# A change to a kernel

A Trainium2 kernel in raw Bass. Each change is traced through the code before it is run; then its result is given, and at the end why.

## The inputs

The reference program's inputs, by name, type and shape:

~~~text
L0_attn_x: float32 [2, 1024, 128]
L0_attn_w_down_q: float32 [64, 128]
L0_attn_w_down_kv: float32 [64, 128]
L0_attn_w_up_q: float32 [1024, 64]
L0_attn_w_up_k: float32 [1024, 64]
L0_attn_w_up_v: float32 [1024, 64]
L0_attn_w_out: float32 [128, 1024]
L0_attn_ln_scale: float32 [128]
L0_attn_ln_bias: float32 [128]
L0_ffn_gate_w: float32 [128, 8]
L0_ffn_gate_b: float32 [8]
L0_ffn_w1: float32 [8, 128, 512]
L0_ffn_b1: float32 [8, 512]
L0_ffn_w2: float32 [8, 512, 128]
L0_ffn_b2: float32 [8, 128]
L0_c: float32 [2, 128]
L0_wmod: float32 [128, 768]
~~~

## The kernel

This version passes the check below. Parts that the changes do not touch are left out, as marked.

~~~python
from contextlib import ExitStack
import numpy as np
import concourse.bass as bass
from concourse import mybir
ALU = mybir.AluOpType
ACT = mybir.ActivationFunctionType
AX = mybir.AxisListType
F32 = mybir.dt.float32
F32R = mybir.dt.float32r
I32 = mybir.dt.int32
P = 128
B, S, D = 2, 1024, 128
H, DH, LAT = 16, 64, 64
NT = B * S // P
TB = S // P
HP = H // 2
NPAIR = B * HP
HALF = 512
NSTEP = 2 * TB
E, F = 8, 512
NSL = 24
EPS = 1e-5
SCALE = 0.125
def ge(eng, sem, value):
    if not (isinstance(value, int) and value <= 0):
        eng.wait_ge(sem, value)
def ge_all(eng, *waits):
    for _, v in waits:
        if not isinstance(v, int):
            eng.compute_val(v)
    for sem, v in waits:
        ge(eng, sem, v)
def build(nc, t, out, dbg=None):
    ctx = ExitStack()
    with ctx:
        def sb(name, shape, dt=F32):
            return ctx.enter_context(nc.sbuf_tensor(name, shape, dt))
        def pb(name, shape=(P, HALF), dt=F32):
            return ctx.enter_context(nc.psum_tensor(name, list(shape), dt))
        def sem(name):
            return ctx.enter_context(nc.semaphore(name))
# ... lines 42 to 62 left out
        cos_sb = sb("cos_sb", [P, S])
        sin_sb = sb("sin_sb", [P, S])
        wqk = sb("wqk", [P, 2, P])
        us = sb("us", [P, 2, S])
        vs = sb("vs", [P, 2, S])
        xh = sb("xh", [P, 2, S], F32R)
# ... lines 69 to 82 left out
        rd_dram = nc.dram_tensor("rd_dram", [2, 2, HALF], F32, kind="Internal").ap()
        o_dram = nc.dram_tensor("o_dram", [NPAIR, P, S], F32, kind="Internal").ap()
# ... lines 85 to 115 left out
        xs_dram = nc.dram_tensor("xs_dram", [NSL * P, D], F32, kind="Internal").ap()
        ys_dram = nc.dram_tensor("ys_dram", [NSL * P, D], F32, kind="Internal").ap()
# ... lines 118 to 120 left out
        ps_x = pb("ps_x")
        names = ("init modps modsb silu crep bst mvr std rstd xn h0r hnx trp tre cps cev lps lev c "
                 "dve pool scores exp pv add maxps maxr nm u uev den denev rcp mul oev rope gps gev yps yev ytp ybk h2x h2tp h2te lgp lgx ex2 pre rtd cnt xwx sc ga xtp xte hps hev_a hev_d yo yoe fin"
                 ).split()
        s = {n: sem("s_" + n) for n in names}
        d_in, d_in2, d_in3 = sem("d_in"), sem("d_in2"), sem("d_in3")
        d_w = sem("d_w")
        d_cv = sem("d_cv")
        d_swap = [sem("d_swap0"), sem("d_swap1")]
        d_pq = [sem("d_pq0"), sem("d_pq1")]
        d_p2 = [sem("d_p20"), sem("d_p21")]
        d_m = [sem("d_m0"), sem("d_m1")]
        d_d1 = sem("d_d1")
# ... lines 134 to 143 left out
        def n_score(p, st, h):
            return 32 * p + 2 * st + h + 1
        def n_add(p, st, h):
            half, kt = divmod(st, TB)
            return 28 * p + 14 * half + 2 * (max(kt, 1) - 1) + h + 1
        def step_before(p, st, n):
            st -= n
            if st < 0:
                p, st = p - 1, st + NSTEP
            return None if isinstance(p, int) and p < 0 else (p, st)
        def pairs(eng, body):
            body(0, 0)
            with eng.Fori(1, NPAIR - 3, 2) as p:
                body(p, 1)
                body(p + 1, 0)
            for q in range(NPAIR - 3, NPAIR):
                body(q, q % 2)
        def last(p):
            return isinstance(p, int) and p >= NPAIR - 1
        def last2(p):
            return isinstance(p, int) and p >= NPAIR - 2
        MAXN = [0, 0, 0, 0, 3, 3, 3, 3, 4, 3, 3, 3, 3, 4, 0, 0]
        @block.tensor
        def _(pe):
            pe.wait_ge(s["crep"], 1)
            pe.wait_ge(d_in3, 80)
            for b in range(B):
                for n in range(2):
                    nc.tensor.matmul(ps_s[2 * b + n][:, 0:3 * D], c_rep[:, b, :], wmod_sb[:, n * 3 * D:(n + 1) * 3 * D],
                                     start=True, stop=True).then_inc(s["modps"], 1)
            pe.wait_ge(d_vo, 32)
            for n in range(2):
                for j in range(4):
                    for h in range(2):
# ... lines 178 to 189 left out
            for g in range(4):
                pe.wait_ge(s["tre"], g + 1)
                nc.tensor.matmul(ps_s[g][:], wd_sb[:], hT[:, g * HALF:(g + 1) * HALF],
                                 start=True, stop=True).then_inc(s["cps"], 1)
            pe.wait_ge(s["gev"], 2)
            for g in range(2):
                for n in range(8):
                    k = 8 * g + n
                    ins = nc.tensor.matmul(ps_m[g][:, n * LAT:(n + 1) * LAT], hT[:, k * P:(k + 1) * P],
                                           wd_sb[:, LAT:2 * LAT], start=True, stop=True)
                ins.then_inc(s["lps"], 1)
            def up(q, j):
                h, half = divmod(j, 2)
                if j == 0:
                    ge(pe, s["denev"], 2 * q - 3)
                ge(pe, s["uev"], 4 * q + j)
                if j == 0:
                    pe.wait_ge(d_w, 64 * (q + 1))
                nc.tensor.matmul(ps_x[:], wqk[:, h, :], cT[:, bass.ds((q // HP) * S + half * HALF, HALF)],
                                 start=True, stop=True).then_inc(s["u"], 1)
            def maxima(q, par, n):
                h, r = divmod(n, 16)
                qt, kh = divmod(r, 2)
                if r == 0:
                    pe.wait_ge(d_pq[h], 64 * (q + 1))
                ge(pe, s["maxr"], 32 * q + n - 1)
                qs = qq[:, par, h, :].rearrange("p (m t) -> p t m", t=TB)
                nc.tensor.matmul(ps_m[n % 2][:], qs[:, qt, :], kk[:, par, h, kh * HALF:(kh + 1) * HALF],
                                 start=True, stop=True).then_inc(s["maxps"], 1)
            def score(p, par, st, h):
                half, kt = divmod(st, TB)
                if st == 0:
                    pe.wait_ge(d_p2[h], 32 * (p + 1))
                before = step_before(p, st, 2)
                if before:
                    ge(pe, s["exp"], n_score(*before, h))
                bank = ps_s[2 * (st % 2) + h]
                nc.tensor.matmul(bank[:], kk[:, par, h, kt * P:(kt + 1) * P], qq[:, par, h, half * HALF:(half + 1) * HALF],
                                 start=True, stop=False)
                if st == 0:
                    pe.wait_ge(d_m[h], 16 * (p + 1))
                nc.tensor.matmul(bank[:], k2[0:65, par, h, kt * P:(kt + 1) * P], q2[0:65, par, h, half * HALF:(half + 1) * HALF],
                                 start=False, stop=True).then_inc(s["scores"], 1)
            def pv(p, par, st):
                half, kt = divmod(st, TB)
                if st == 0:
                    pe.wait_ge(d_cv, 16 * (p + 1))
                if kt == 0:
                    ge(pe, s["oev"], 2 * p + half)
                for h in range(2):
                    pe.wait_ge(s["exp"], n_score(p, st, h))
                    ins = nc.tensor.matmul(ps_o[64 * h:64 * h + 64, :], cv[:, par, kt, :], probs[:, st % 4, h, :],
                                           start=(kt == 0), stop=(kt == TB - 1))
                ins.then_inc(s["pv"], 1)
            def denominators(p, half):
                pe.wait_ge(s["add"], n_add(p, TB * half + TB - 1, 1))
                for h in range(2):
                    ins = nc.tensor.matmul(ps_x[32 * h:32 * h + 32, :], ones[:], acc[:, half, h, :], start=True, stop=True)
                ins.then_inc(s["den"], 1)
            for j in range(4):
                if j == 0:
                    pe.wait_ge(s["cev"], 4)
                up(0, j)
            for n in range(32):
                maxima(0, 0, n)
            for j in range(4):
                up(1, j)
            def pair(p, par):
                for st in range(NSTEP):
                    score(p, par, st, 0)
                    score(p, par, st, 1)
                    if not last(p):
                        for n in range(sum(MAXN[:st]), sum(MAXN[:st + 1])):
                            maxima(p + 1, 1 - par, n)
                    if st > 0:
                        pv(p, par, st - 1)
                    if st == 2 and not (isinstance(p, int) and p == 0):
                        pe.wait_ge(s["uev"], 4 * (p + 2) if not last(p) else 4 * NPAIR)
                        denominators(p - 1, 1)
                    if st == 10:
                        if isinstance(p, int) and p == 0:
                            pe.wait_ge(s["uev"], 8)
                        else:
                            pe.wait_ge(s["denev"], 2 * p)
                        denominators(p, 0)
                    if st in (11, 12, 13) and not last2(p):
                        up(p + 2, st - 11)
                if not last2(p):
                    up(p + 2, 3)
                pv(p, par, NSTEP - 1)
            pairs(pe, pair)
            pe.wait_ge(s["denev"], 2 * NPAIR - 1)
            denominators(NPAIR - 1, 1)
            def project(g):
                pe.wait_ge(d_on[g % 2], 16 * (g // 2 + 1))
                for j in range(HP):
                    ins = nc.tensor.matmul(ps_s[g % 2][:], g_all[:, j, :], on[g % 2][:, j, :],
                                           start=(j == 0), stop=(j == HP - 1))
                ins.then_inc(s["yps"], 1)
            def attn_back(g):
                pe.wait_ge(s["yev"], g + 1)
                if g >= 2:
                    pe.wait_ge(s["ybk"], g - 1)
                for n in range(4):
                    ins = nc.tensor.transpose(ps_s[2 + g % 2][:, n * P:(n + 1) * P], aT[:, g % 2, n * P:(n + 1) * P], ident[:])
                ins.then_inc(s["ytp"], 1)
            def logits(g):
# ... lines 297 to 307 left out
                ins.then_inc(s["lgp"], 1)
            pe.wait_ge(s["oev"], 2 * NPAIR)
            for g in range(5):
                if g < 4:
# ... lines 312 to 318 left out
            def slots_T(k, n):
                ge(pe, s["xte"], k - 1)
                nc.tensor.transpose(ps_m[n % 2][:, 0:P], xs[:, k, :], ident[:]).then_inc(s["xtp"], 1)
            pe.wait_ge(d_xs, 16)
            def up_e(k, n):
                pe.wait_ge(s["xte"], k + 1)
                pe.wait_ge(d_wp[n], 12 * (k - n) + 48)
                ge(pe, s["hev_a"], k - 1)
                ge(pe, s["hev_d"], k - 1)
                for c in range(4):
                    ins = nc.tensor.matmul(ps_s[n % 2 + (c & 2)][:, c * P:(c + 1) * P], w1_sb[n][:, c * P:(c + 1) * P], xT[n % 2],
                                           start=True, stop=True)
                ins.then_inc(s["hps"], 1)
            def down_e(k, n):
                pe.wait_ge(s["hev_a"], k + 1)
                pe.wait_ge(s["hev_d"], k + 1)
                ge(pe, s["yoe"], k - 1)
                for c in range(4):
                    ins = nc.tensor.matmul((ps_o, ps_x)[n % 2][:, 0:D], hid[n % 2][:, c * P:(c + 1) * P],
                                           w2_sb[n][:, c * P:(c + 1) * P], start=(c == 0), stop=(c == 3))
                ins.then_inc(s["yo"], 1)
# ... lines 340 to 346 left out
        def _(act):
            act.wait_ge(d_in, 16)
            nc.scalar.activation(c_e[:, 0, :], c_col[:], ACT.Exp, scale=-1.0).then_inc(s["silu"], 1)
            for n in range(4):
                act.wait_ge(s["modps"], n + 1)
                dst = mod[:, n // 2, 3 * (n % 2):3 * (n % 2) + 3, :].rearrange("p a d -> p (a d)")
                nc.scalar.copy(dst, ps_s[n][:, 0:3 * D]).then_inc(s["modsb"], 1)
            for n in range(2):
                act.wait_ge(s["gps"], n + 1)
                nc.scalar.copy(g_all[:, 4 * n:4 * n + 4, :].rearrange("p j d -> p (j d)"), ps_m[n][:]).then_inc(s["gev"], 1)
            for r in range(2):
                act.wait_ge(s["std"], r + 1)
                nc.scalar.activation(sd[:, 1, :], sd[:, 0, :], ACT.Sqrt).then_inc(s["rstd"], 1)
            act.wait_ge(d_in3, 80)
            for g in range(4):
                act.wait_ge(s["trp"], g + 1)
                nc.scalar.activation(hT[:, g * HALF:(g + 1) * HALF], ps_s[g % 4][:], ACT.Identity,
                                     bias=lns[:, 1:2], scale=lns[:, 0:1]).then_inc(s["tre"], 1)
            for g in range(4):
                act.wait_ge(s["cps"], g + 1)
                nc.scalar.copy(cT[:, g * HALF:(g + 1) * HALF], ps_s[g][:]).then_inc(s["cev"], 1)
            def up_out(q, j):
                h, half = divmod(j, 2)
                act.wait_ge(s["u"], 4 * q + j + 1)
                if half == 0:
                    ge(act, d_swap[h], 64 * q)
                    ge(act, s["rope"], 5 * (2 * q - 2 + h) + 5)
                nc.scalar.copy(us[:, h, half * HALF:(half + 1) * HALF], ps_x[:]).then_inc(s["uev"], 1)
            def expo(p, st, h):
                act.wait_ge(s["scores"], n_score(p, st, h))
                before = step_before(p, st, 4)
                if before:
                    bp, bst_ = before
                    if h == 0:
                        act.wait_ge(s["pv"], 16 * bp + bst_ + 1)
                    act.wait_ge(s["add"], n_add(bp, bst_, h))
                nc.scalar.activation(probs[:, st % 4, h, :], ps_s[2 * (st % 2) + h][:], ACT.Exp,
                                     scale=SCALE).then_inc(s["exp"], 1)
            def o_out(p, half):
                act.wait_ge(s["pv"], 16 * p + 8 * half + 8)
                ge(act, d_sp[half], 16 * p)
                nc.scalar.copy(ou[:, half, :], ps_o[:]).then_inc(s["oev"], 1)
            act.wait_ge(s["gps"], 2)
            for q in range(2):
                for j in range(4):
                    up_out(q, j)
            def pair(p, par):
                for st in range(NSTEP):
                    expo(p, st, 0)
                    expo(p, st, 1)
                    if st == 8:
                        o_out(p, 0)
                    if st in (12, 13, 14) and not last2(p):
                        up_out(p + 2, st - 12)
                if not last2(p):
                    up_out(p + 2, 3)
                o_out(p, 1)
            pairs(act, pair)
            for g in range(-1, 4):
                if g < 3:
                    n = g + 1
                    act.wait_ge(s["yps"], n + 1)
                    if n >= 2:
                        act.wait_ge(s["ytp"], n - 1)
                    nc.scalar.copy(aT[:, n % 2, :], ps_s[n % 2][:]).then_inc(s["yev"], 1)
                if g >= 0:
                    act.wait_ge(s["std"], 3 + g)
                    nc.scalar.activation(sd[:, 1, 4 * g:4 * g + 4], sd[:, 0, 4 * g:4 * g + 4], ACT.Sqrt).then_inc(s["rstd"], 1)
                    act.wait_ge(s["h2tp"], g + 1)
                    nc.scalar.copy(h2T[:, g * HALF:(g + 1) * HALF], ps_m[g % 2][:]).then_inc(s["h2te"], 1)
            act.wait_ge(s["lgx"], 1)
            nc.scalar.activation(rt[:, 1, :, :], rt[:, 0, :, :], ACT.Exp).then_inc(s["ex2"], 1)
            for k in range(NSL):
                n = k % 4
                act.wait_ge(s["xtp"], k + 1)
                ge(act, s["hps"], k - 1)
                nc.scalar.copy(xT[n % 2], ps_m[n % 2][:, 0:P]).then_inc(s["xte"], 1)
                act.wait_ge(s["hps"], k + 1)
                ge(act, s["yo"], k - 1)
                for c in range(2):
                    ins = nc.scalar.activation(hid[n % 2][:, c * P:(c + 1) * P], ps_s[n % 2][:, c * P:(c + 1) * P], ACT.Relu,
# ... lines 428 to 430 left out
        def _(pool):
            nc.gpsimd.memset(ident[:], 0.0).then_inc(s["pool"], 1)
            pool.wait_ge(s["pool"], 1)
            nc.gpsimd.affine_select(out=ident[:], in_=ident[:], compare_op=ALU.not_equal, fill=1.0, base=0,
                                    pattern=[[-1, P]], channel_multiplier=1).then_inc(s["init"], 1)
            nc.gpsimd.memset(ones_sq[:], 1.0)
            nc.gpsimd.memset(zero[:], 0.0).then_inc(s["pool"], 1)
            pool.wait_ge(s["pool"], 2)
            nc.gpsimd.affine_select(out=tri[:], in_=ones_sq[:], compare_op=ALU.is_gt, fill=0.0, base=0,
                                    pattern=[[1, P]], channel_multiplier=-1)
            nc.gpsimd.iota(rev[:], [[-1, E]], base=E, channel_multiplier=0, allow_small_or_imprecise_dtypes=True)
            nc.gpsimd.iota(thr[:], [[P, NT]], base=0, channel_multiplier=0, allow_small_or_imprecise_dtypes=True)
            nc.gpsimd.iota(tix[:], [[1, NSL]], base=0, channel_multiplier=0,
                           allow_small_or_imprecise_dtypes=True).then_inc(s["init"], 1)
            def add(p, st, h):
                half, kt = divmod(st, TB)
                pool.wait_ge(s["exp"], n_score(p, st, h))
                if kt == 1:
                    first = probs[:, (st - 1) % 4, h, :]
                    ge(pool, s["den"], 2 * p + half - 1)
                else:
                    first = acc[:, half, h, :]
                    pool.wait_ge(s["add"], n_add(p, st, h) - 2)
                nc.gpsimd.tensor_tensor(acc[:, half, h, :], first, probs[:, st % 4, h, :], ALU.add).then_inc(s["add"], 1)
            def pair(p, par):
                for st in range(NSTEP):
                    if st % TB:
                        add(p, st, 0)
                        add(p, st, 1)
            pairs(pool, pair)
            pool.wait_ge(s["xwx"], 1)
            pool.wait_ge(s["sc"], 1)
            pool.wait_ge(d_zero, 16 * NSL)
            for k in range(NT):
                nc.gpsimd.indirect_dma_start(out=xs_dram, out_offset=bass.IndirectOffsetOnAxis(ap=slot[:, k:k + 1], axis=0),
                                             in_=xw[:, k, :], in_offset=None).then_inc(d_sc, 16)
            for n in range(4):
                pool.wait_ge(d_ys[n], 16 * (NSL // 4))
            for k in range(NT):
                nc.gpsimd.indirect_dma_start(out=yg[:, k, :], out_offset=None, in_=ys_dram,
                                             in_offset=bass.IndirectOffsetOnAxis(ap=slot[:, k:k + 1], axis=0)).then_inc(d_yg, 16)
        @block.vector
        def _(dve):
            seq = [0]
            def then(ins):
                seq[0] += 1
                ins.then_inc(s["dve"], 1)
                dve.wait_ge(s["dve"], seq[0])
# ... lines 479 to 485 left out
            then(nc.vector.reciprocal(c_e[:, 2, :], c_e[:, 1, :]))
            then(nc.vector.tensor_tensor(c_e[:, 0, :], c_e[:, 2, :], c_col[:], ALU.mult))
            for b in range(B):
                ins = nc.vector.tensor_copy(c_rep[:, b, :], c_e[:, 0, b:b + 1].to_broadcast([P, P]))
            ins.then_inc(s["crep"], 1)
            def normalise(dst, src, arrived):
# ... lines 492 to 502 left out
                for k in range(NT):
                    ins = nc.vector.tensor_scalar(dst[:, k, :], src[:, k, :], mv[:, k, 0:1], sd[:, 0, k:k + 1],
                                                  ALU.subtract, ALU.mult)
                    if dst is hn:
                        ins.then_inc(s["hnx"], 1)
                return ins
            rounds = [0]
            def x_here(k):
                if k == 0:
                    dve.wait_ge(d_in2, 64)
# ... lines 513 to 515 left out
            for b in range(B):
                tb = slice(b * TB, (b + 1) * TB)
                then(nc.vector.tensor_tensor(h0[:, tb, :], h0[:, tb, :], mod[:, b, 1:2, :].to_broadcast([P, TB, D]), ALU.mult))
                then(nc.vector.tensor_tensor(h0[:, tb, :], h0[:, tb, :], mod[:, b, 0:1, :].to_broadcast([P, TB, D]), ALU.add))
            normalise(hn, h0, lambda k: None)
            for b in range(B):
                gates = mod[:, b, 2:6:3, :]
                then(nc.vector.tensor_scalar(g_tmp[:, b, :, :], gates, 0.0, 2.0, ALU.is_ge, ALU.mult))
                then(nc.vector.tensor_scalar(g_abs[:, b, :, :], gates, -1.0, 0.25, ALU.mult, ALU.max))
                then(nc.vector.tensor_tensor(gates, gates, g_abs[:, b, :, :], ALU.max))
                then(nc.vector.scalar_tensor_tensor(out=gates, in0=g_tmp[:, b, :, :], scalar=-1.0, in1=gates,
                                                    op0=ALU.add, op1=ALU.mult))
            for g in range(2):
                dve.wait_ge(s["lps"], g + 1)
                nc.vector.tensor_copy(c_all[:, 8 * g:8 * g + 8, :].rearrange("p a l -> p (a l)"),
                                      ps_m[g][:]).then_inc(s["lev"], 1)
            def rope(q, h):
                n = 5 * (2 * q + h)
                dve.wait_ge(s["uev"], 4 * q + 2 * h + 2)
                dve.wait_ge(d_swap[h], 64 * (q + 1))
                ge(dve, d_pq[h], 64 * q)
                ge(dve, d_p2[h], 32 * q)
                nc.vector.tensor_tensor(us[:, h, :], us[:, h, :], cos_sb[:], ALU.mult).then_inc(s["rope"], 1)
                nc.vector.tensor_tensor(vs[:, h, :], vs[:, h, :], sin_sb[:], ALU.mult).then_inc(s["rope"], 1)
                dve.wait_ge(s["rope"], n + 2)
                nc.vector.tensor_tensor(us[:, h, :], us[:, h, :], vs[:, h, :], ALU.add).then_inc(s["rope"], 1)
                dve.wait_ge(s["rope"], n + 3)
                nc.vector.tensor_copy(xh[:, h, :], us[:, h, :]).then_inc(s["rope"], 1)
                dve.wait_ge(s["rope"], n + 4)
                nc.vector.tensor_tensor(vs[:, h, :], us[:, h, :], xh[:, h, :].bitcast(F32), ALU.subtract).then_inc(s["rope"], 1)
            def reduce_max(q, n):
                h, r = divmod(n, 16)
                qt, kh = divmod(r, 2)
                dve.wait_ge(s["maxps"], 32 * q + n + 1)
                if r == 0:
                    ge(dve, s["nm"], 2 * q + h - 1)
                nc.vector.reduce_max(mx[:, h, kh, qt:qt + 1], ps_m[n % 2][:], AX.X).then_inc(s["maxr"], 1)
            def neg_max(q, h):
                dve.wait_ge(s["maxr"], 32 * q + 16 * (h + 1))
                ge(dve, d_m[h], 16 * q)
                nc.vector.tensor_reduce(nm[:, h, :], mx[:, h, :, :].rearrange("p k t -> p t k"), AX.X, ALU.max,
                                        negate=True).then_inc(s["nm"], 1)
            def den_out(p, half):
                dve.wait_ge(s["den"], 2 * p + half + 1)
                ge(dve, d_d1, 32 * (2 * p + half))
                nc.vector.tensor_copy(den[:], ps_x[0:64, :]).then_inc(s["denev"], 1)
            def recip(p, half):
                dve.wait_ge(d_d1, 32 * (2 * p + half + 1))
                nc.vector.reciprocal(rc[:, half, :, :], denc[:, half, :, :]).then_inc(s["rcp"], 1)
            def divide(p, half):
                dve.wait_ge(d_d3, 32 * (2 * p + half + 1))
                dve.wait_ge(s["oev"], 2 * p + half + 1)
                nc.vector.tensor_tensor(ou[:, half, :], ou[:, half, :], rr[:, half, :], ALU.mult).then_inc(s["mul"], 1)
            dve.wait_ge(d_in3, 80)
            rope(0, 0)
            rope(0, 1)
            for n in range(32):
                reduce_max(0, n)
                if n % 16 == 15:
                    neg_max(0, n // 16)
            rope(1, 0)
            def pair(p, par):
                if not last(p):
                    rope(p + 1, 1)
                first = isinstance(p, int) and p == 0
                for st in range(2, NSTEP):
                    if st == 2 and not first:
                        den_out(p - 1, 1)
                    if st == 11:
                        den_out(p, 0)
                    if not last(p):
                        for n in range(sum(MAXN[:st]), sum(MAXN[:st + 1])):
                            reduce_max(p + 1, n)
                            if n % 16 == 15:
                                neg_max(p + 1, n // 16)
                    if st == 5 and not first:
                        recip(p - 1, 1)
                    if st == 9 and not first:
                        divide(p - 1, 1)
                    if st == 13:
                        recip(p, 0)
                if not last2(p):
                    rope(p + 2, 0)
                divide(p, 0)
            pairs(dve, pair)
            den_out(NPAIR - 1, 1)
            recip(NPAIR - 1, 1)
            divide(NPAIR - 1, 1)
            def block_out(g):
                b = g // 2
                ts = slice(4 * g, 4 * g + 4)
                wide = lambda m: mod[:, b, m:m + 1, :].to_broadcast([P, 4, D])
                dve.wait_ge(s["ytp"], g + 1)
                a_ps = ps_s[2 + g % 2][:].rearrange("p (t d) -> p t d", d=D)
                ins = nc.vector.tensor_tensor(h0[:, ts, :], a_ps, h0[:, ts, :], ALU.add)
                ins.then_inc(s["ybk"], 1)
                dve.wait_ge(s["ybk"], g + 1)
                then(nc.vector.tensor_tensor(h0[:, ts, :], h0[:, ts, :], wide(2), ALU.mult))
                then(nc.vector.tensor_tensor(x_sb[:, ts, :], x_sb[:, ts, :], h0[:, ts, :], ALU.add))
                for k in range(4 * g, 4 * g + 4):
                    ins = nc.vector.bn_stats(bst[:, k, :], x_sb[:, k, :])
# ... lines 617 to 623 left out
                for k in range(4 * g, 4 * g + 4):
                    ins = nc.vector.tensor_scalar(h2[:, k, :], x_sb[:, k, :], mv[:, k, 0:1], sd[:, 0, k:k + 1],
                                                  ALU.subtract, ALU.mult)
                then(ins)
                then(nc.vector.tensor_tensor(h2[:, ts, :], h2[:, ts, :], wide(4), ALU.mult))
                nc.vector.tensor_tensor(h2[:, ts, :], h2[:, ts, :], wide(3), ALU.add).then_inc(s["h2x"], 1)
            for g in range(4):
                block_out(g)
# ... lines 632 to 636 left out
            V = nc.vector
            then(V.tensor_tensor(lg[:], ps_o[:, 0:NT * E].rearrange("p (t e) -> p t e", e=E), row(gb_sb[:]), ALU.add))
            then(V.reduce_max(rs[:, 0, :], lg[:], AX.X))
            V.tensor_tensor(rt[:, 0], lg[:], tok(0), ALU.subtract).then_inc(s["lgx"], 1)
            dve.wait_ge(s["ex2"], 1)
            then(V.reduce_sum(rs[:, 1, :], rt[:, 1], AX.X))
            then(V.reciprocal(rs[:, 2, :], rs[:, 1, :]))
            then(V.tensor_tensor(lg[:], rt[:, 1], tok(2), ALU.mult))
            then(V.reduce_max(rs[:, 3, :], lg[:], AX.X))
            then(V.tensor_tensor(rt[:, 2], lg[:], tok(3), ALU.is_equal))
            then(V.tensor_tensor(rt[:, 3], rt[:, 2], row(rev[:]), ALU.mult))
            then(V.reduce_max(rs[:, 4, :], rt[:, 3], AX.X))
            then(V.tensor_tensor(rt[:, 4], rt[:, 3], tok(4), ALU.is_equal))
            then(V.scalar_tensor_tensor(out=rt[:, 5], in0=rt[:, 4], scalar=-2.0, in1=lg[:], op0=ALU.mult, op1=ALU.add))
            then(V.reduce_max(rs[:, 5, :], rt[:, 5], AX.X))
            then(V.tensor_tensor(rt[:, 6], rt[:, 5], tok(5), ALU.is_equal))
# ... lines 653 to 698 left out
            for k in range(NSL):
# ... lines 700 to 702 left out
                for c in range(2, 4):
                    ins = V.tensor_scalar(hid[n % 2][:, c * P:(c + 1) * P], ps_s[2 + n % 2][:, c * P:(c + 1) * P],
                                          b1_sb[:, n, c:c + 1], 0.0, ALU.add, ALU.max)
                ins.then_inc(s["hev_d"], 1)
                dve.wait_ge(s["yo"], k + 1)
                ge(dve, d_ys[n], 16 * (k // 4))
                V.tensor_tensor(ys[:, n, :], (ps_o, ps_x)[n % 2][:, 0:D], b2_sb[:, n, :], ALU.add).then_inc(s["yoe"], 1)
            dve.wait_ge(d_yg, 16 * NT)
            for g in range(4):
                b = g // 2
                ts = slice(4 * g, 4 * g + 4)
                then(V.tensor_tensor(yg[:, ts, :], yg[:, ts, :], mod[:, b, 5:6, :].to_broadcast([P, 4, D]), ALU.mult))
                V.tensor_tensor(x_sb[:, ts, :], x_sb[:, ts, :], yg[:, ts, :], ALU.add).then_inc(s["fin"], 1)
        @block.sync
        def _(sp):
# ... lines 718 to 723 left out
            sp.dma_start(wd_sb[:], t["wd"]).then_inc(d_in3, 16)
            sp.dma_start(cos_sb[:], t["cos"]).then_inc(d_in3, 16)
            sp.dma_start(sin_sb[:], t["sin"]).then_inc(d_in3, 16)
            sp.dma_start(wuv_sb, t["wuv"]).then_inc(d_vo, 16)
            sp.dma_start(wo_sb, t["wo"]).then_inc(d_vo, 16)
            sp.dma_start(gw_sb[:], t["gate_w"]).then_inc(d_gw, 16)
            sp.dma_start(gb_sb[:], t["gate_b"].to_broadcast([P, E])).then_inc(d_gw, 16)
            def weights(q):
                ge_all(sp,
                       (s["u"], 4 * q),
                       (s["c"], 1))
                j = q % HP
                for h in range(2):
                    sp.dma_start(wqk[0:64, h, 0:64], t["wq"][j, h]).then_inc(d_w, 16)
                    sp.dma_start(wqk[64:128, h, 64:128], t["wk"][j, h]).then_inc(d_w, 16)
            def values(q, par):
                ge_all(sp,
                       (s["pv"], 16 * (q - 1)),
                       (s["lev"], 2))
                b = q // HP
                sp.dma_start(cv[:, par, :, :], c_all[:, bass.ds(b * TB, TB), :]).then_inc(d_cv, 16)
            def swap(q, h):
                ge_all(sp,
                       (s["uev"], 4 * q + 2 * h + 2),
                       (d_p2[h], 32 * q),
                       (d_pq[h], 64 * q))
                for a in range(4):
                    c = a ^ 1
                    sp.dma_start(vs[32 * a:32 * a + 32, h, :], us[32 * c:32 * c + 32, h, :]).then_inc(d_swap[h], 16)
            def place(q, par, h):
                ge_all(sp,
                       (s["rope"], 5 * (2 * q + h) + 5),
                       (s["scores"], 32 * (q - 1)))
                xf = xh[:, h, :].bitcast(F32)
                lo = vs[:, h, :]
                sp.dma_start(qq[0:64, par, h, :].bitcast(F32), xf[0:64, :]).then_inc(d_pq[h], 16)
                sp.dma_start(qq[64:128, par, h, :].bitcast(F32), xf[0:64, :]).then_inc(d_pq[h], 16)
                sp.dma_start(kk[0:64, par, h, :].bitcast(F32), xf[64:128, :]).then_inc(d_pq[h], 16)
                sp.dma_start(kk[64:128, par, h, :].bitcast(F32), lo[64:128, :]).then_inc(d_pq[h], 16)
                sp.dma_start(q2[0:64, par, h, :].bitcast(F32), lo[0:64, :]).then_inc(d_p2[h], 16)
                sp.dma_start(k2[0:64, par, h, :].bitcast(F32), xf[64:128, :]).then_inc(d_p2[h], 16)
            def max_row(q, par, h):
                ge_all(sp,
                       (s["nm"], 2 * q + h + 1),
                       (s["scores"], 32 * (q - 1)))
                sp.dma_start(q2[64:65, par, h, :].bitcast(F32), nm[:, h, :].bitcast(F32)).then_inc(d_m[h], 16)
            def den_cols(p, half):
                sp.wait_ge(s["denev"], 2 * p + half + 1)
                for h in range(2):
                    sp.dma_start(denc[:, half, h, :], den[32 * h:32 * h + 1, :]).then_inc(d_d1, 16)
            def inv_rows(p, half):
                sp.wait_ge(s["rcp"], 2 * p + half + 1)
                sp.dma_start(rd_dram[half].rearrange("h (p f) -> p h f", f=4), rc[:, half, :, :]).then_inc(d_d2, 16)
            def inv_spread(p, half):
                sp.wait_ge(d_d2, 16 * (2 * p + half + 1))
                for h in range(2):
                    sp.dma_start(rr[64 * h:64 * h + 64, half, :],
                                 rd_dram[half, h:h + 1, :].to_broadcast([64, HALF])).then_inc(d_d3, 16)
            def spill(p, half):
                ge_all(sp,
                       (s["mul"], 2 * p + half + 1),
                       (s["mul"], 1))
                sp.dma_start(o_dram[p, :, half * HALF:(half + 1) * HALF], ou[:, half, :]).then_inc(d_sp[half], 16)
            sp.wait_ge(s["c"], 1)
            weights(0)
            weights(1)
            sp.wait_ge(s["lev"], 2)
            values(0, 0)
            for h in range(2):
                swap(0, h)
            for h in range(2):
                place(0, 0, h)
            swap(1, 0)
            for h in range(2):
                max_row(0, 0, h)
            swap(1, 1)
            def pair(p, par):
                first = isinstance(p, int) and p == 0
                if not last(p):
                    place(p + 1, 1 - par, 0)
                    values(p + 1, 1 - par)
                if not last2(p):
                    weights(p + 2)
                if not last(p):
                    place(p + 1, 1 - par, 1)
                if not first:
                    den_cols(p - 1, 1)
                    inv_rows(p - 1, 1)
                    inv_spread(p - 1, 1)
                if not last(p):
                    max_row(p + 1, 1 - par, 0)
                if not first:
                    spill(p - 1, 1)
                den_cols(p, 0)
                if not last2(p):
                    swap(p + 2, 0)
                inv_rows(p, 0)
                if not last(p):
                    max_row(p + 1, 1 - par, 1)
                inv_spread(p, 0)
                if not last2(p):
                    swap(p + 2, 1)
                spill(p, 0)
            pairs(sp, pair)
            p = NPAIR - 1
            den_cols(p, 1)
            inv_rows(p, 1)
            inv_spread(p, 1)
            spill(p, 1)
            sp.wait_ge(s["init"], 2)
            for k in range(NSL):
                sp.dma_start(xs_dram[k * P:(k + 1) * P, :], zero[:]).then_inc(d_zero, 16)
            ge_all(sp,
                   (d_sp[0], 16 * NPAIR),
                   (d_sp[1], 16 * NPAIR))
            for g in range(4):
                b, half = divmod(g, 2)
                if g >= 2:
                    sp.wait_ge(s["yps"], g - 1)
                sp.dma_start(on[g % 2], o_dram[b * HP:(b + 1) * HP, :, half * HALF:(half + 1) * HALF].rearrange("j p n -> p j n")
                             ).then_inc(d_on[g % 2], 16)
            sp.wait_ge(s["sc"], 2)
# ... lines 846 to 859 left out
            for j in range(NSL - 4, NSL):
                sp.wait_ge(s["yoe"], j + 1)
                sp.dma_start(ys_dram[j * P:(j + 1) * P, :], ys[:, j % 4, :]).then_inc(d_ys[j % 4], 16)
            if out is not None:
                for g in range(4):
                    sp.wait_ge(s["fin"], g + 1)
# ... lines 866 to 868 left out
            if dbg:
                n = 0
                for name, src in (("o", o_dram), ("h0", h0), ("mod", mod), ("cT", cT), ("qq",qq),("kk",kk),("q2",q2),("k2",k2)):
                    if name in dbg:
                        a = src[:] if name != "o" else src
                        if name in ("qq","kk","q2","k2"): a = src[0:64].bitcast(F32)
                        sp.dma_start(dbg[name], a).then_inc(d_dbg, 16)
                        n += 16
                sp.wait_ge(d_dbg, n)
def tables():
    inv_freq = 1.0 / 10000.0 ** (np.arange(0, DH, 2, dtype=np.float32) / DH)
    freqs = np.outer(np.arange(S, dtype=np.float32), inv_freq)
    cos = np.concatenate([np.cos(freqs), np.cos(freqs)], -1)[:, ::2].T
    sin = np.concatenate([np.sin(freqs), np.sin(freqs)], -1)[:, ::2].T
    return (np.ascontiguousarray(np.concatenate([cos] * 4), dtype=np.float32),
            np.ascontiguousarray(np.concatenate([-sin, sin] * 2), dtype=np.float32))
def layout(i):
    def up(w):
        w = np.asarray(w).reshape(HP, 2, DH // 2, 2, LAT).transpose(0, 1, 4, 3, 2)
        return np.ascontiguousarray(w.reshape(HP, 2, LAT, DH))
# ... lines 889 to 906 left out
def kernel(**inputs):
    import concourse.bacc as bacc
    from concourse.bass_utils import run_bass_kernel_spmd
    nc = bacc.Bacc("TRN2", target_bir_lowering=False, num_devices=1)
    arrays = layout(inputs)
    aps = {n: nc.dram_tensor(f"in_{n}", a.shape, mybir.dt.from_np(a.dtype), kind="ExternalInput").ap()
           for n, a in arrays.items()}
    out = nc.dram_tensor("out_dram", [B * S, D], F32, kind="ExternalOutput").ap()
    build(nc, aps, out)
    r = run_bass_kernel_spmd(nc, [{f"in_{n}": a for n, a in arrays.items()}], core_ids=[0])
    return r.results[0]["out_dram"].reshape(B, S, D)
~~~

## The check

Each version is built for the chip and then run in the instruction-level simulator with its race detector on. The run must end, and the outputs must be finite and agree with the reference within bounds. A version can fail by a data race, a semaphore race, a deadlock, NaN or inf, wrong values, a read of memory that it has not written, or a refusal by the build. The simulator fills memory that was never written with NaN and refuses most reads of bytes that still belong to an earlier tile. The race detector takes semaphore waits and drains, with what follows from them, as order. Queue order serves between TensorE's matmuls and transposes, except in the row-tile case below; on another engine it does not order a compute instruction's write after an earlier compute instruction's read, whatever the distance. It also counts as data races, when nothing orders them, two engines on one PSUM bank and 32-partition quadrant, reads included; two matmuls from different row tiles of one tiling mode into one bank and quadrant; and two Pool instructions in which different Q7 cores both read or both write the same 16 partitions, the cores being counted from each operand's start partition. A wait on an engine's compute instruction covers its earlier compute instructions. Most reads of SBUF or PSUM bytes last written under another tensor's name are refused, padding included.

## Change 1, to the kernel above

~~~diff
--- before.py
+++ after.py
@@ -162,7 +162,8 @@
             return isinstance(p, int) and p >= NPAIR - 1
         def last2(p):
             return isinstance(p, int) and p >= NPAIR - 2
-        MAXN = [0, 0, 0, 0, 3, 3, 3, 3, 4, 3, 3, 3, 3, 4, 0, 0]
+        MAXN = [0, 0, 0, 2, 3, 3, 3, 3, 3, 3, 3, 3, 3, 3, 0, 0]
+        UP_STEPS = (6, 7, 8, 9)
         @block.tensor
         def _(pe):
             pe.wait_ge(s["crep"], 1)
@@ -201,7 +202,7 @@
             def up(q, j):
                 h, half = divmod(j, 2)
                 if j == 0:
-                    ge(pe, s["denev"], 2 * q - 3)
+                    ge(pe, s["denev"], 2 * q - 4)
                 ge(pe, s["uev"], 4 * q + j)
                 if j == 0:
                     pe.wait_ge(d_w, 64 * (q + 1))
@@ -255,29 +256,34 @@
             for j in range(4):
                 up(1, j)
             def pair(p, par):
+                first = isinstance(p, int) and p == 0
                 for st in range(NSTEP):
+                    todo = [] if last(p) else list(range(sum(MAXN[:st]), sum(MAXN[:st + 1])))
                     score(p, par, st, 0)
+                    for n in todo[:1]:
+                        maxima(p + 1, 1 - par, n)
                     score(p, par, st, 1)
-                    if not last(p):
-                        for n in range(sum(MAXN[:st]), sum(MAXN[:st + 1])):
-                            maxima(p + 1, 1 - par, n)
+                    for n in todo[1:2]:
+                        maxima(p + 1, 1 - par, n)
                     if st > 0:
                         pv(p, par, st - 1)
-                    if st == 2 and not (isinstance(p, int) and p == 0):
-                        pe.wait_ge(s["uev"], 4 * (p + 2) if not last(p) else 4 * NPAIR)
+                    elif not first:
+                        pv(p - 1, 1 - par, NSTEP - 1)
+                    for n in todo[2:]:
+                        maxima(p + 1, 1 - par, n)
+                    if st == 2 and not first:
+                        ge(pe, s["denev"], 2 * p - 1)
                         denominators(p - 1, 1)
+                    if st in UP_STEPS and not last2(p):
+                        up(p + 2, st - UP_STEPS[0])
                     if st == 10:
-                        if isinstance(p, int) and p == 0:
-                            pe.wait_ge(s["uev"], 8)
+                        if last2(p):
+                            pe.wait_ge(s["denev"], 2 * p)
                         else:
-                            pe.wait_ge(s["denev"], 2 * p)
+                            pe.wait_ge(s["uev"], 4 * (p + 3))
                         denominators(p, 0)
-                    if st in (11, 12, 13) and not last2(p):
-                        up(p + 2, st - 11)
-                if not last2(p):
-                    up(p + 2, 3)
-                pv(p, par, NSTEP - 1)
             pairs(pe, pair)
+            pv(NPAIR - 1, 1, NSTEP - 1)
             pe.wait_ge(s["denev"], 2 * NPAIR - 1)
             denominators(NPAIR - 1, 1)
             def project(g):
@@ -370,7 +376,7 @@
                 act.wait_ge(s["u"], 4 * q + j + 1)
                 if half == 0:
                     ge(act, d_swap[h], 64 * q)
-                    ge(act, s["rope"], 5 * (2 * q - 2 + h) + 5)
+                    ge(act, s["rope"], 10 * (2 * q - 2 + h) + 10)
                 nc.scalar.copy(us[:, h, half * HALF:(half + 1) * HALF], ps_x[:]).then_inc(s["uev"], 1)
             def expo(p, st, h):
                 act.wait_ge(s["scores"], n_score(p, st, h))
@@ -394,14 +400,14 @@
                 for st in range(NSTEP):
                     expo(p, st, 0)
                     expo(p, st, 1)
+                    if st == 0 and not (isinstance(p, int) and p == 0):
+                        o_out(p - 1, 1)
                     if st == 8:
                         o_out(p, 0)
-                    if st in (12, 13, 14) and not last2(p):
-                        up_out(p + 2, st - 12)
-                if not last2(p):
-                    up_out(p + 2, 3)
-                o_out(p, 1)
+                    if st in UP_STEPS and not last2(p):
+                        up_out(p + 2, st - UP_STEPS[0])
             pairs(act, pair)
+            o_out(NPAIR - 1, 1)
             for g in range(-1, 4):
                 if g < 3:
                     n = g + 1
@@ -529,20 +535,28 @@
                 dve.wait_ge(s["lps"], g + 1)
                 nc.vector.tensor_copy(c_all[:, 8 * g:8 * g + 8, :].rearrange("p a l -> p (a l)"),
                                       ps_m[g][:]).then_inc(s["lev"], 1)
-            def rope(q, h):
-                n = 5 * (2 * q + h)
-                dve.wait_ge(s["uev"], 4 * q + 2 * h + 2)
-                dve.wait_ge(d_swap[h], 64 * (q + 1))
-                ge(dve, d_pq[h], 64 * q)
-                ge(dve, d_p2[h], 32 * q)
-                nc.vector.tensor_tensor(us[:, h, :], us[:, h, :], cos_sb[:], ALU.mult).then_inc(s["rope"], 1)
-                nc.vector.tensor_tensor(vs[:, h, :], vs[:, h, :], sin_sb[:], ALU.mult).then_inc(s["rope"], 1)
-                dve.wait_ge(s["rope"], n + 2)
-                nc.vector.tensor_tensor(us[:, h, :], us[:, h, :], vs[:, h, :], ALU.add).then_inc(s["rope"], 1)
-                dve.wait_ge(s["rope"], n + 3)
-                nc.vector.tensor_copy(xh[:, h, :], us[:, h, :]).then_inc(s["rope"], 1)
-                dve.wait_ge(s["rope"], n + 4)
-                nc.vector.tensor_tensor(vs[:, h, :], us[:, h, :], xh[:, h, :].bitcast(F32), ALU.subtract).then_inc(s["rope"], 1)
+            def rope(q, h, half, step):
+                n = 10 * (2 * q + h) + 5 * half
+                c = slice(half * HALF, (half + 1) * HALF)
+                if half == 0:
+                    dve.wait_ge(s["uev"], 4 * q + 2 * h + 2)
+                    dve.wait_ge(d_swap[h], 64 * (q + 1))
+                    ge(dve, d_pq[h], 64 * q)
+                    ge(dve, d_p2[h], 32 * q)
+                if step == 0:
+                    nc.vector.tensor_tensor(us[:, h, c], us[:, h, c], cos_sb[:, c], ALU.mult).then_inc(s["rope"], 1)
+                if step == 1:
+                    nc.vector.tensor_tensor(vs[:, h, c], vs[:, h, c], sin_sb[:, c], ALU.mult).then_inc(s["rope"], 1)
+                if step == 2:
+                    dve.wait_ge(s["rope"], n + 2)
+                    nc.vector.tensor_tensor(us[:, h, c], us[:, h, c], vs[:, h, c], ALU.add).then_inc(s["rope"], 1)
+                if step == 3:
+                    dve.wait_ge(s["rope"], n + 3)
+                    nc.vector.tensor_copy(xh[:, h, c], us[:, h, c]).then_inc(s["rope"], 1)
+                if step == 4:
+                    dve.wait_ge(s["rope"], n + 4)
+                    nc.vector.tensor_tensor(vs[:, h, c], us[:, h, c], xh[:, h, c].bitcast(F32),
+                                            ALU.subtract).then_inc(s["rope"], 1)
             def reduce_max(q, n):
                 h, r = divmod(n, 16)
                 qt, kh = divmod(r, 2)
@@ -567,18 +581,25 @@
                 dve.wait_ge(s["oev"], 2 * p + half + 1)
                 nc.vector.tensor_tensor(ou[:, half, :], ou[:, half, :], rr[:, half, :], ALU.mult).then_inc(s["mul"], 1)
             dve.wait_ge(d_in3, 80)
-            rope(0, 0)
-            rope(0, 1)
+            ROPE = [(h, half, step) for h in range(2) for half in range(2) for step in range(5)]
+            for piece in ROPE:
+                rope(0, *piece)
             for n in range(32):
                 reduce_max(0, n)
                 if n % 16 == 15:
                     neg_max(0, n // 16)
-            rope(1, 0)
+            for piece in ROPE:
+                rope(1, *piece)
             def pair(p, par):
-                if not last(p):
-                    rope(p + 1, 1)
                 first = isinstance(p, int) and p == 0
-                for st in range(2, NSTEP):
+                rest = list(ROPE)
+                def rope_on(n):
+                    for _ in range(n if not last2(p) else 0):
+                        if rest:
+                            rope(p + 2, *rest.pop(0))
+                for st in range(NSTEP):
+                    if st == 1 and not first:
+                        divide(p - 1, 0)
                     if st == 2 and not first:
                         den_out(p - 1, 1)
                     if st == 11:
@@ -588,16 +609,17 @@
                             reduce_max(p + 1, n)
                             if n % 16 == 15:
                                 neg_max(p + 1, n // 16)
+                            if st >= 10:
+                                rope_on(1)
                     if st == 5 and not first:
                         recip(p - 1, 1)
                     if st == 9 and not first:
                         divide(p - 1, 1)
                     if st == 13:
                         recip(p, 0)
-                if not last2(p):
-                    rope(p + 2, 0)
-                divide(p, 0)
+                rope_on(20)
             pairs(dve, pair)
+            divide(NPAIR - 1, 0)
             den_out(NPAIR - 1, 1)
             recip(NPAIR - 1, 1)
             divide(NPAIR - 1, 1)
@@ -752,7 +774,7 @@
                     sp.dma_start(vs[32 * a:32 * a + 32, h, :], us[32 * c:32 * c + 32, h, :]).then_inc(d_swap[h], 16)
             def place(q, par, h):
                 ge_all(sp,
-                       (s["rope"], 5 * (2 * q + h) + 5),
+                       (s["rope"], 10 * (2 * q + h) + 10),
                        (s["scores"], 32 * (q - 1)))
                 xf = xh[:, h, :].bitcast(F32)
                 lo = vs[:, h, :]
@@ -794,37 +816,39 @@
             for h in range(2):
                 place(0, 0, h)
             swap(1, 0)
+            swap(1, 1)
             for h in range(2):
                 max_row(0, 0, h)
-            swap(1, 1)
             def pair(p, par):
                 first = isinstance(p, int) and p == 0
                 if not last(p):
                     place(p + 1, 1 - par, 0)
-                    values(p + 1, 1 - par)
+                    place(p + 1, 1 - par, 1)
+                if not first:
+                    spill(p - 1, 0)
                 if not last2(p):
                     weights(p + 2)
                 if not last(p):
-                    place(p + 1, 1 - par, 1)
+                    values(p + 1, 1 - par)
                 if not first:
                     den_cols(p - 1, 1)
                     inv_rows(p - 1, 1)
                     inv_spread(p - 1, 1)
+                if not last2(p):
+                    swap(p + 2, 0)
                 if not last(p):
                     max_row(p + 1, 1 - par, 0)
                 if not first:
                     spill(p - 1, 1)
+                if not last2(p):
+                    swap(p + 2, 1)
                 den_cols(p, 0)
-                if not last2(p):
-                    swap(p + 2, 0)
                 inv_rows(p, 0)
                 if not last(p):
                     max_row(p + 1, 1 - par, 1)
                 inv_spread(p, 0)
-                if not last2(p):
-                    swap(p + 2, 1)
-                spill(p, 0)
             pairs(sp, pair)
+            spill(NPAIR - 1, 0)
             p = NPAIR - 1
             den_cols(p, 1)
             inv_rows(p, 1)
~~~

### Trace

1. Hunks in order.
 - `MAXN` is redistributed; `UP_STEPS` is new.
 - PE `up`: the `denev` bound changes from 2q-3 to 2q-4 (bank ps_x).
 - PE `pair`: maxima (ps_m) are split around the scores. The last `pv` of a pair moves into step 0 of the next (ps_o, probs, cv). Ups move to steps 6-9, and the waits before `denominators` change (ps_x).
 - ACT `up_out`: the rope count becomes 10 per head (us).
 - ACT `pair`: `o_out(p-1, 1)` moves to the next pair's step 0; up_out moves to steps 6-9.
 - DVE `rope`: ten pieces per head (us, vs, xh, cos_sb, sin_sb). Rope of p+2 runs wholly in pair p; `divide(p, 0)` moves to step 1 of pair p+1.
 - SP: rope count in `place`; the prologue and pair orders change; `spill(p, 0)` moves to the next pair.

2. MAXN. The sum is 2 + 10*3 = 32, as needed. Prefix sums are 2 after step 3, then 5, 8, 11, 14, 17 (step 8), 20, 23, 26, 29, 32 (step 13). Thus n=15, with `neg_max(p+1, 0)`, falls in DVE step 8, and n=31 in step 13. PE and DVE use the same prefixes and the same n order. `maxima` waits for maxr 32q+n-1, so bank n%2 has been read by reduce n-2 before it is rewritten.

3. Can ps_x be overwritten before it is read? In pair p, `up(p+2, 0)` waits for denev 2(p+2)-4 = 2p, which is `den_out(p-1, 1)`, the last denominators issued before it (step 2). Ups j=1..3 wait for uev 4q+j, the preceding eviction. At step 10, `pe.wait_ge(s["uev"], 4 * (p + 3))` equals 4(p+2)+4, all four ups evicted. For p=0 this is 12, for p=13 it is 64. For p=14 and 15 denev 2p covers the step-2 denominators. At step 2 denev 2p-1 is `den_out(p-1, 0)`; the removed uev wait is implied by step 10 of the previous pair. The tail waits for denev 31. Every ps_x handover is ordered.

4. Does the delayed `pv(p-1, 1-par, 15)` lose its operands?
 - probs slot 3 is rewritten by expo(p, 3), which waits for pv 16(p-1)+16 = 16p, exactly that pv.
 - cv[1-par] is rewritten by `values(p+1)`, which waits for pv 16p.
 - ps_o: `o_out(p-1, 1)` waits for pv 16p, and `pv(p, 0)` waits for oev 2p.
 - Parity: the Fori body at p odd has par 1, so 1-par = 0 is right for p-1; the final call uses 1 for pair 15.
 
 For progress: score(p,0) needs exp of (p-1,14). The pv needs exp of (p-1,15). ACT then runs expo(p,0), o_out. PE step 1 waits for oev only after scoring step 1. There is no cycle.

5. `o_out(p-1, 1)` waits for d_sp[1] 16(p-1). In the first Fori trip this is a register value of 0, which is met at once, and ou[1] has had no earlier spill then. At p=2 it needs spill(0,1), issued in SP pair 1 after divide(0,1) at DVE step 9 of pair 1. That is earlier on all queues.

6. Rope pieces. n = 10(2q+h)+5*half. For q=0 the four groups start at 0, 5, 10, 15; for q=1 at 20 to 35. Waits n+2, n+3, n+4 precede steps 2, 3, 4, covering us and vs, then us, then xh, and the rewrite of vs after its read in step 2. ROPE runs h, half, step in that nesting, so increments match the counts even when reduce_max is interleaved. Half 1 does not repeat the DMA waits, but half 0 on the same engine waited d_swap[h] 64(q+1), which covers all four full-width copies, plus d_pq and d_p2. The slices are 512 columns of [P,2,S] tensors and of cos_sb and sin_sb, all loaded whole.

7. Does the new rope count reach every reader? `up_out` waits 10(2q-2+h)+10: rope of (q-1,h) finished. At q=1, h=0 this is 10, h=1 is 20. `place` uses 10(2q+h)+10. No other printed line waits on s["rope"]. up_out also waits d_swap[h] 64q, so copies out of us by the previous swap have ended before us is rewritten. `swap(p+2, h)` waits d_p2 32(p+2) and d_pq 64(p+2), so place(p+1) has read vs.

8. Prologue. SP: place(0,*) after rope 10 and 20, then swap(1,0) and swap(1,1), which wait for uev 6 and 8, then max_row(0,*). PE runs 32 maxima before up(1). Those need only DVE reductions and d_pq; neg_max has no positive DMA wait at q=0. weights(1) needs u 4. So uev 8 arrives without max_row, and rope(1) on DVE follows both swaps. max_row then unblocks score(0,0). No cycle.

9. Steady-state deadlock, middle pair p=5. SP: place(6,*) needs rope 130 and 140, done at DVE's end of pair 4, and scores 160. spill(4,0) needs mul 9 from divide(4,0) at DVE step 1, whose d_d3 comes from inv_spread(4,0), already issued. weights(7) needs u 28. values(6) needs pv 80, PE step 0. den_cols(4,1) needs denev 10 (DVE step 2), inv_rows needs rcp 10 (DVE step 5). swap(7,0) needs uev 30 (ACT step 7). max_row(6,0) needs nm 13 (DVE step 8), spill(4,1) mul 10 (DVE step 9), swap(7,1) uev 32 (ACT step 9), den_cols(5,0) denev 11 (DVE step 11).

 DVE's first rope piece, step 10, needs swap(7,0); the eleventh, in step 13, needs swap(7,1). Both lie before den_cols(5,0) on SP, and nothing ahead of them waits for DVE beyond step 9. recip(5,0) at step 13 needs den_cols(5,0), after swap(7,1). PE steps 6-9 need d_w 512 from weights(7) and ACT evictions issued one step earlier. All waits point backward.

10. Moving `spill(p, 0)`: is the order on rd_dram, rr and d_d3 lost? inv_rows(p,0) rewrites rd_dram[0] after SP has passed spill(p-1,0), whose mul wait implies d_d3 of inv_spread(p-1,0); the same wait covers divide's read of rr[0]. For half 1, spill(p-1,1) precedes inv_rows(p,1). The d_d3 increments stay separated: inv_spread(p-1,1) is issued after spill(p-1,0) and inv_spread(p,0) after spill(p-1,1). ACT's o_out(p,0) at step 8 waits d_sp[0] 16p, issued early in SP pair p. In the tail, spill(15,0) follows divide(15,0), which DVE runs first after its loop. mul order stays (p,0), (p,1).

11. Bank conflicts elsewhere. A score's two matmuls stay adjacent and maxima use ps_m, so no accumulation group is split. Within ps_s, the score waits on exp are untouched. The Trainium skill's PSUM page makes two engines in one bank and quadrant an error; steps 2 to 4 show semaphores between them for ps_m, ps_x and ps_o. xh is read through `.bitcast(F32)` under the same name, and place(q,h) waits for both rope halves.

12. Weighing. No fault was found. The riskiest new access is the early up into ps_x at step 6 after denominators(p-1, 1); `ge(pe, s["denev"], 2 * q - 4)` closes it at 2p. Remaining doubt lies in the register-valued wait at 0 and in extra symbolic values inside Fori, where nothing printed shows a refusal. The forecast is a pass.

Verdict before the run: it passes the check (chance of passing: 80 in 100).

### Result

The version passed the check.

## Why change 1 passed

A near version failed with a data race:

~~~text
PsumBankConflict: PSUM bank conflict (core 0): PE WRITE(ps_x) and the earlier DVE READ(ps_x) both use PSUM bank 7, partitions 0-31, and nothing orders them: the earlier instruction is DVE instruction #1076 and engine PE is only synchronized with DVE instructions through #1075.
Prior Instruction I-6009 : DVE TensorCopy wait:S[d_d1]>=928 out=[dt.float32@den_set:[[512, 64], [1, 512]]] in=[dt.float32@ps_x_set:[[512, 64], [1, 512]]]  update:S[s_denev]++1
[cut]
~~~

From that version to this one:

~~~diff
--- before.py
+++ after.py
@@ -278,5 +278,8 @@
                         up(p + 2, st - UP_STEPS[0])
                     if st == 10:
-                        pe.wait_ge(s["uev"], 4 * NPAIR if last2(p) else 4 * (p + 3))
+                        if last2(p):
+                            pe.wait_ge(s["denev"], 2 * p)
+                        else:
+                            pe.wait_ge(s["uev"], 4 * (p + 3))
                         denominators(p, 0)
             pairs(pe, pair)
~~~

The riskiest place was step 10 of the last pairs, where `denominators(p, 0)` rewrites `ps_x`. Up to p=13, `pe.wait_ge(s["uev"], 4 * (p + 3))` is safe: it waits for the four ups of pair p+2, and the first of those passed `ge(pe, s["denev"], 2 * q - 4)`, which is 2p. In pairs 14 and 15 no up is issued, so `pe.wait_ge(s["denev"], 2 * p)` orders the write itself.

The near version waited there for uev 4*NPAIR = 64, already met in pair 13. Its message names the DVE TensorCopy with `S[d_d1]>=928`. Since 928 = 32*29, this is `den_out(14, 1)`, which raises denev to 30 = 2*15. The PE write is then likely `denominators(15, 0)`, PE being ordered only through DVE #1075. In pair 14 the maxima for pair 15 wait on `maxr`, which follows `den_out(13, 1)` on DVE; pair 15 has no maxima. The kernel before the change waited for denev 2p in every pair after 0.

The deciding rule stands in the message and in the Trainium skill's PSUM page: two engines on one PSUM bank and quadrant need an order between them. The differing lines supply it.

On a chip. No chip run of this version is shown, and a pass in the simulator leaves that open.

The trace in hindsight. The forecast was right. Step 3 decided it, with "For p=14 and 15 denev 2p covers the step-2 denominators": 28 and 30, the values reached by `den_out(13, 1)` and `den_out(14, 1)`.

Step 3's "the removed uev wait is implied by step 10 of the previous pair" is loose for p=15: pair 14 waits there for denev 28, and uev 64 was met in pair 13. The order still holds.

Step 7's "No other printed line waits on s["rope"]" overlooks the waits inside `rope` for n+2, n+3 and n+4, which step 6 had checked.

The pass settles step 12's doubts about the zero register wait and the symbolic values.

To carry over. When moved work lets one wait stand in for another on a shared PSUM bank, check the final iterations, where that work is skipped: a count that is already met orders nothing there.
